# A change to a kernel

A Trainium2 kernel in Tile for eight cores. Each change is traced through the code before it is run; then its result is given, and at the end why.

## The inputs

From the reference program:

~~~python
kernel_name = 'mk_flamingo_gated_d1_seqx_r4_14b053'
~~~

The reference program's inputs, by name, type and shape, before any split over the cores:

~~~text
x: bfloat16 [32, 100, 256]
ctx_1024: bfloat16 [32, 361, 256]
g_xattn: bfloat16 [1]
g_ffn: bfloat16 [1]
L0_xattn_Wq: bfloat16 [256, 256]
L0_xattn_bq: bfloat16 [256]
L0_xattn_Wk: bfloat16 [256, 256]
L0_xattn_bk: bfloat16 [256]
L0_xattn_Wv: bfloat16 [256, 256]
L0_xattn_bv: bfloat16 [256]
L0_xattn_Wo: bfloat16 [256, 256]
L0_xattn_bo: bfloat16 [256]
L0_ffn_gate_weight: bfloat16 [8, 256]
L0_ffn_gate_bias: bfloat16 [8]
L0_ffn_up_weights: bfloat16 [8, 128, 256]
L0_ffn_down_weights: bfloat16 [8, 256, 128]
L0_ffn_shared_up_weight: bfloat16 [512, 256]
L0_ffn_shared_down_weight: bfloat16 [256, 512]
~~~

## The kernel

This version passes the check below.

~~~python
import numpy as np
import ml_dtypes
import concourse.tile as tile
from concourse import bass, mybir
BF = mybir.dt.bfloat16
F32 = mybir.dt.float32
ACT = mybir.ActivationFunctionType
ALU = mybir.AluOpType
AX = mybir.AxisListType
EIGHT = ("core_a", "core_b", "hbm")
GROUPS = [list(range(8))]
NB, SQ, SK, D, H = 4, 100, 361, 256, 16
KT = ((0, 121), (121, 120), (241, 120))
TT = ((0, 96), (96, 96), (192, 96), (288, 112))
def input_shard_spec():
    return {
        "x": (EIGHT, None, None),
        "ctx_1024": (EIGHT, None, None),
        "L0_ffn_up_weights": (EIGHT, None, None),
        "L0_ffn_down_weights": (EIGHT, None, None),
        "L0_ffn_shared_up_weight": (("core_a", "core_b"), "hbm"),
        "L0_ffn_shared_down_weight": ("hbm", ("core_a", "core_b")),
    }
def kernel(tc, ins, outs):
    nc = tc.nc
    out = outs[0].rearrange("b s d -> (b s) d").rearrange("(r t) d -> r t d", r=8)
    x = ins["x"].rearrange("b s d -> (b s) d")
    ctx = ins["ctx_1024"].rearrange("b s d -> (b s) d")
    ident_np = np.eye(128, dtype=np.float32).astype(ml_dtypes.bfloat16)
    p32 = np.arange(128) % 32
    mask_np = np.stack([(p32 < 16) * 0.25, (p32 >= 16) * 0.25], 1).astype(np.float32)
    ident_d = nc.inline_tensor(ident_np, name="ident_c")
    mask_d = nc.inline_tensor(mask_np, name="mask_c")
    with (
        tc.sbuf_pool(name="const", bufs=1) as cp,
        tc.sbuf_pool(name="work", bufs=2) as wp,
        tc.sbuf_pool(name="pp", bufs=3) as ppool,
        tc.psum_pool(name="scp", bufs=4) as scp,
        tc.psum_pool(name="avp", bufs=1) as avp,
        tc.psum_pool(name="gpp", bufs=3) as gpp,
    ):
        def gp(shape, dt=F32):
            return gpp.tile(shape, dt, name="gp", tag="gp")
        xall = cp.tile([128, 4, D], BF, name="xall")
        xq = cp.tile([100, 4, D], BF, name="xq")
        cg = [cp.tile([128, 3, D], BF, name=f"ctx{g}") for g in range(4)]
        wk, wq, wv, wo = (cp.tile([128, 2, D], BF, name=n) for n in ("wk", "wq", "wv", "wo"))
        ident = cp.tile([128, 128], BF, name="ident")
        mask = cp.tile([128, 2], F32, name="mask")
        bqk = cp.tile([128, 4], BF, name="bqk")
        gts = cp.tile([128, 2], BF, name="gts")
        gbias = cp.tile([128, 8], BF, name="gbias")
        wup = cp.tile([128, D], BF, name="wup")
        wdn = cp.tile([128, 2, 128], BF, name="wdn")
        wsu = cp.tile([128, 128], BF, name="wsu")
        wsd = cp.tile([128, 128], BF, name="wsd")
        gw = cp.tile([8, D], BF, name="gw")
        bvp = cp.tile([128, 2], BF, name="bvp")
        bor = cp.tile([1, D], BF, name="bor")
        def ctx_load(eng, g):
            if g < 3:
                eng.dma_start(out=cg[g][:], in_=ctx[g * 384:(g + 1) * 384, :].rearrange("(t p) d -> p t d", p=128))
            else:
                eng.dma_start(out=cg[3][:, 0:2, :], in_=ctx[1152:1408, :].rearrange("(t p) d -> p t d", p=128))
                eng.dma_start(out=cg[3][0:36, 2, :], in_=ctx[1408:1444, :])
        def w_load(eng, t, name):
            eng.dma_start(out=t[:], in_=ins[name].rearrange("(k p) d -> p k d", p=128))
        nc.sync.dma_start(out=xq[:, 0, :], in_=x[0:100, :])
        ctx_load(nc.scalar, 0)
        nc.scalar.preload_act_table_set("natural_log_exp_and_others")
        nc.sync.dma_start(out=ident[:], in_=ident_d[:, :])
        w_load(nc.sync, wk, "L0_xattn_Wk")
        w_load(nc.sync, wq, "L0_xattn_Wq")
        nc.gpsimd.dma_start(out=mask[:], in_=mask_d[:, :])
        nc.sync.dma_start(out=bqk[:, 2:4], in_=ins["L0_xattn_bk"].rearrange("(k p) -> p k", p=128))
        nc.sync.dma_start(out=bqk[:, 0:2], in_=ins["L0_xattn_bq"].rearrange("(k p) -> p k", p=128))
        w_load(nc.sync, wv, "L0_xattn_Wv")
        ctx_load(nc.sync, 1)
        nc.sync.dma_start(out=xq[:, 1:4, :], in_=x[100:400, :].rearrange("(t p) d -> p t d", p=100))
        nc.sync.dma_start(out=wup[:], in_=ins["L0_ffn_up_weights"].rearrange("e i h -> (e i) h"))
        nc.sync.dma_start(out=wdn[:], in_=ins["L0_ffn_down_weights"].rearrange("e (k p) i -> p (e k) i", p=128))
        nc.sync.dma_start(out=wsu[:], in_=ins["L0_ffn_shared_up_weight"][:, :])
        nc.sync.dma_start(out=wsd[:], in_=ins["L0_ffn_shared_down_weight"][:, :])
        ctx_load(nc.sync, 2)
        ctx_load(nc.sync, 3)
        for u in range(2):
            for c in range(2):
                r0 = c * 128 + u * 64
                nc.sync.dma_start(out=wo[c * 64:c * 64 + 64, u, :], in_=ins["L0_xattn_Wo"][r0:r0 + 64, :])
                nc.gpsimd.dma_start(out=bvp[c * 64:c * 64 + 64, u:u + 1], in_=ins["L0_xattn_bv"][r0:r0 + 64][:, None])
        nc.sync.dma_start(out=xall[:96, 0:3, :], in_=x[0:288, :].rearrange("(t p) d -> p t d", p=96))
        nc.sync.dma_start(out=xall[:112, 3, :], in_=x[288:400, :])
        nc.gpsimd.dma_start(out=bor[:], in_=ins["L0_xattn_bo"][None, :])
        nc.gpsimd.dma_start(out=gts[:, 0:1], in_=ins["g_xattn"][None, :].to_broadcast([128, 1]))
        nc.gpsimd.dma_start(out=gts[:, 1:2], in_=ins["g_ffn"][None, :].to_broadcast([128, 1]))
        nc.gpsimd.dma_start(out=gbias[:], in_=ins["L0_ffn_gate_bias"][None, :].to_broadcast([128, 8]))
        nc.gpsimd.dma_start(out=gw[:], in_=ins["L0_ffn_gate_weight"][:, :])
        ones = cp.tile([128, 2, 32], BF, name="ones")
        nc.vector.memset(ones[:], 0.0)
        nc.vector.memset(ones[:, 0, 0:16], 1.0)
        nc.vector.memset(ones[:, 1, 16:32], 1.0)
        onerow = cp.tile([1, 128], BF, name="onerow")
        nc.vector.memset(onerow[:], 1.0)
        vz = cp.tile([128, 12, 8, 64], BF, name="vz")
        vzu = vz[:].rearrange("p a h e -> p (a h e)").bitcast(mybir.dt.uint32)
        for j in range(4):
            nc.gpsimd.memset(vzu[:, j * 768:(j + 1) * 768], 0)
        epst = cp.tile([128, 1], F32, name="epst")
        nc.vector.memset(epst[:], 1e-5)
        sent = cp.tile([128, 4, 32], F32, name="sent")
        nc.gpsimd.memset(sent[:], 3.0e38)
        sfp = cp.tile([128, 4, 2, 8], F32, name="sfp")
        nc.gpsimd.memset(sfp[:], -3.0e38)
        def layernorm(src, n, dst):
            st = wp.tile([128, 6], F32, name="st", bufs=4)
            mv = wp.tile([128, 2], F32, name="mv", bufs=4)
            rs = wp.tile([128, 1], F32, name="rs", bufs=4)
            nc.vector.bn_stats(out=st[:n], in_=src)
            nc.vector.bn_aggr(out=mv[:n], in_=st[:n])
            nc.scalar.activation(rs[:n], mv[:n, 1:2], ACT.Ln, bias=epst[:n])
            nc.scalar.activation(rs[:n], rs[:n], ACT.Exp, scale=-0.5)
            nc.vector.tensor_scalar(out=dst, in0=src, scalar1=mv[:n, 0:1], scalar2=rs[:n], op0=ALU.subtract, op1=ALU.mult)
        tg = cp.tile([128, 2], F32, name="tg")
        xnT = cp.tile([128, 2, 400], BF, name="xnT")
        xns = [cp.tile([128, D], BF, name=f"xn{i}") for i in range(4)]
        qb = cp.tile([128, 2, 2, 400], BF, name="qb")
        def ln1_t(i):
            ps = gp([128, 2, 128], BF)
            for k in range(2):
                nc.tensor.transpose(ps[:, k, 0:100], xns[i][:100, k * 128:(k + 1) * 128], ident[:100, :100])
            nc.vector.tensor_copy(xnT[:, :, i * 100:i * 100 + 100], ps[:, :, 0:100])
        def qproj(lo, hi):
            for c in range(2):
                ps = gp([128, hi - lo])
                for k in range(2):
                    nc.tensor.matmul(ps[:], wq[:, k, c * 128:(c + 1) * 128], xnT[:, k, lo:hi], start=k == 0, stop=k == 1)
                nc.vector.scalar_tensor_tensor(
                    out=qb[:, c, :, lo:hi], in0=ps[:].unsqueeze(1).to_broadcast([128, 2, hi - lo]), scalar=bqk[:, c:c + 1],
                    in1=mask[:].unsqueeze(2).to_broadcast([128, 2, hi - lo]), op0=ALU.add, op1=ALU.mult)
        ctxT = cp.tile([128, 2, 1444], BF, name="ctxT")
        def ctx_group0():
            for k in range(2):
                ps = gp([128, 384], BF)
                for t in range(3):
                    nc.tensor.transpose(ps[:, t * 128:(t + 1) * 128], cg[0][:, t, k * 128:(k + 1) * 128], ident[:])
                if k == 0:
                    nc.vector.tensor_copy(ctxT[:, k, 0:384], ps[:])
                else:
                    nc.scalar.copy(ctxT[:, k, 0:384], ps[:])
        def ctx_group(g):
            w = 384 if g < 3 else 292
            ps = gp([128, 2, 384], BF)
            for t in range(3):
                n = min(128, w - t * 128)
                for k in range(2):
                    nc.tensor.transpose(ps[:, k, t * 128:t * 128 + n], cg[g][:n, t, k * 128:(k + 1) * 128], ident[:n, :n])
            nc.vector.tensor_copy(ctxT[:, :, g * 384:g * 384 + w], ps[:, :, 0:w])
        kT = cp.tile([128, 2, 1444], BF, name="kT")
        def kproj(b, c):
            if True:
                ps = gp([128, SK])
                for k in range(2):
                    nc.tensor.matmul(ps[:], wk[:, k, c * 128:(c + 1) * 128], ctxT[:, k, b * SK:(b + 1) * SK], start=k == 0, stop=k == 1)
                if c == 0 or b == 0:
                    nc.scalar.activation(kT[:, c, b * SK:(b + 1) * SK], ps[:], ACT.Identity, bias=bqk[:, 2 + c:3 + c])
                else:
                    nc.vector.tensor_scalar(out=kT[:, c, b * SK:(b + 1) * SK], in0=ps[:], scalar1=bqk[:, 2 + c:3 + c], scalar2=None, op0=ALU.add)
        def vproj(b, js):
            if True:
                ps = gp([128, len(js), D])
                for jj, j in enumerate(js):
                    k0, kn = KT[j]
                    for k in range(2):
                        nc.tensor.matmul(ps[:kn, jj, :], ctxT[:, k, b * SK + k0:b * SK + k0 + kn], wv[:, k, :], start=k == 0, stop=k == 1)
                kn = KT[js[0]][1]
                src = ps[:kn].rearrange("p j (h a d) -> p (j h) a d", h=8, a=2)
                dst = vz[:kn, b * 3 + js[0]:b * 3 + js[0] + len(js)].rearrange("p j h e -> p (j h) e")
                base = dst[:, :, 0:16]
                dst4 = bass.AP(tensor=base.tensor, offset=base.offset, ap=[base.ap[0], base.ap[1], [48, 2], base.ap[2]])
                nc.vector.tensor_copy(dst4, src)
        attnT = cp.tile([128, 2, 400], BF, name="attnT")
        live = {}
        def scores(m):
            b, j = m // 3, m % 3
            k0, kn = KT[j]
            scs = [scp.tile([128, 512], F32, name="sc") for _ in range(4)]
            p = ppool.tile([128, 4, 400], BF, name="p")
            for c in range(2):
                for i in range(4):
                    r = 32 * i
                    nc.tensor.matmul(
                        scs[i][:kn, c * 200:(c + 1) * 200],
                        kT[r:r + 32, c, b * SK + k0:b * SK + k0 + kn],
                        qb[r:r + 32, c, :, b * SQ:(b + 1) * SQ],
                        start=True, stop=True)
            for i in range(4):
                nc.scalar.activation(p[:kn, i], scs[i][:kn, 0:400], ACT.Exp)
            live[m] = p
        def avstep(m):
            b, j = m // 3, m % 3
            kn = KT[j][1]
            p = live.pop(m)
            if j == 0:
                live["av"] = avp.tile([128, 512], F32, name="av")
            av = live["av"]
            for u in range(2):
                for z in range(2):
                    for ab in range(2):
                        for c in range(2):
                            for i in range(2):
                                q = 32 * (2 * c + i)
                                o = av[q:q + 32, z * 256 + u * 100:z * 256 + u * 100 + 100]
                                w = vz[:kn, b * 3 + j, c * 4 + 2 * u + i, ab * 32:ab * 32 + 32] if z == 0 else ones[:kn, ab, :]
                                nc.tensor.matmul(o, w, p[:kn, 2 * u + i, c * 200 + ab * 100:c * 200 + ab * 100 + 100],
                                                 start=(j == 0 and u == 0 and z == 0 and ab == 0),
                                                 stop=(j == 2 and ab == 1), skip_group_check=True)
            if j == 2:
                lz = wp.tile([128, 200], F32, name="lz")
                rz = wp.tile([128, 200], F32, name="rz")
                nc.scalar.activation(lz[:], av[:, 256:456], ACT.Ln)
                nc.scalar.activation(rz[:], lz[:], ACT.Exp, scale=-1.0)
                nc.vector.tensor_tensor(out=attnT[:, :, b * SQ:(b + 1) * SQ], in0=av[:, 0:200].rearrange("p (u q) -> p u q", u=2),
                                        in1=rz[:].rearrange("p (u q) -> p u q", u=2), op=ALU.mult)
        fmine = cp.tile([128, 768], BF, name="fmine")
        fall = cp.tile([128, 8, 768], BF, name="fall")
        gT = cp.tile([128, 2, 8], BF, name="gT")
        bias = cp.tile([128, D], F32, name="bias")
        xb = cp.tile([128, 4, D], F32, name="xb")
        def ffn_weights():
            ps = gp([128, 768], BF)
            for k in range(2):
                nc.tensor.transpose(ps[:, k * 128:(k + 1) * 128], wup[:, k * 128:(k + 1) * 128], ident[:])
                nc.tensor.transpose(ps[:, 384 + k * 128:384 + (k + 1) * 128], wdn[:, k, :], ident[:])
            nc.tensor.transpose(ps[:, 256:384], wsu[:], ident[:])
            nc.tensor.transpose(ps[:, 640:768], wsd[:], ident[:])
            nc.vector.tensor_copy(fmine[:], ps[:])
            with tc.collective(replica_groups=GROUPS, shared_outs=[fall[:]], sems=1) as cc:
                inc = cc.remote_dma_broadcast_einops(fall[:], fmine[:], remote_sem=cc.sems[0], repeat="R p f -> S p R f")
                cc.wait_inc(cc.sems[0], 16, acquire=[fall[:]])
        def ffn_consts():
            ps = gp([128, 2, 8], BF)
            for k in range(2):
                nc.tensor.transpose(ps[:, k, :], gw[:, k * 128:(k + 1) * 128], ident[:8, :8])
            nc.vector.tensor_copy(gT[:], ps[:])
            bvb = cp.tile([128, 2, 128], BF, name="bvb")
            nc.vector.tensor_copy(bvb[:], bvp[:].unsqueeze(2).to_broadcast([128, 2, 128]))
            ps = gp([128, D])
            for u in range(2):
                nc.tensor.matmul(ps[:], bvb[:, u, :], wo[:, u, :], start=u == 0, stop=False)
            nc.tensor.matmul(ps[:], onerow[:], bor[:], start=False, stop=True)
            nc.vector.tensor_scalar(out=bias[:], in0=ps[:], scalar1=tg[:, 0:1], scalar2=None, op0=ALU.mult)
            for i, (t0, n) in enumerate(TT):
                nc.gpsimd.tensor_tensor(out=xb[:n, i, :], in0=xall[:n, i, :], in1=bias[:n], op=ALU.add)
        mine = cp.tile([128, 4, D], BF, name="mine")
        def ffn(i):
            t0, n = TT[i]
            ps = gp([128, D])
            for u in range(2):
                nc.tensor.matmul(ps[:n], attnT[:, u, t0:t0 + n], wo[:, u, :], start=u == 0, stop=u == 1)
            x1 = wp.tile([128, D], F32, name="x1", bufs=4)
            nc.vector.scalar_tensor_tensor(out=x1[:n], in0=ps[:n], scalar=tg[:n, 0:1], in1=xb[:n, i, :], op0=ALU.mult, op1=ALU.add)
            xn = wp.tile([128, D], BF, name="xn2")
            layernorm(x1[:n], n, xn[:n])
            yield
            ps = gp([128, 2, 128], BF)
            for k in range(2):
                nc.tensor.transpose(ps[:, k, 0:n], xn[:n, k * 128:(k + 1) * 128], ident[:n, :n])
            xT = wp.tile([128, 2, 128], BF, name="xT")
            nc.vector.tensor_copy(xT[:, :, 0:n], ps[:, :, 0:n])
            yield
            lg = gp([128, 8])
            for k in range(2):
                nc.tensor.matmul(lg[:n], xT[:, k, 0:n], gT[:, k, :], start=k == 0, stop=k == 1)
            sc = wp.tile([128, 8], F32, name="rsc")
            nc.scalar.activation(sc[:n], lg[:n], ACT.Exp, scale=-1.0)
            nc.vector.tensor_scalar(out=sc[:n], in0=sc[:n], scalar1=1.0, scalar2=None, op0=ALU.add)
            nc.vector.reciprocal(sc[:n], sc[:n])
            sf = sfp[:, i]
            nc.vector.tensor_tensor(out=sf[:n, :, 0:4], in0=sc[:n].rearrange("p (g e) -> p g e", g=2), in1=gbias[:n].rearrange("p (g e) -> p g e", g=2), op=ALU.add)
            t8 = wp.tile([128, 2, 8], F32, name="t8")
            for g in range(2):
                nc.vector.max(out=t8[:n, g, :], in_=sf[:n, g, :])
            gs = wp.tile([128, 2], F32, name="gs")
            nc.vector.tensor_tensor(out=gs[:n], in0=t8[:n, :, 0], in1=t8[:n, :, 1], op=ALU.add)
            mk = wp.tile([128, 8], F32, name="mk")
            for g in range(2):
                nc.vector.scalar_tensor_tensor(out=mk[:n, g * 4:g * 4 + 4], in0=gs[:n, 0:1].to_broadcast([n, 4]), scalar=gs[:n, 1:2],
                                               in1=sf[:n, g, 0:4], op0=ALU.is_ge if g == 0 else ALU.is_lt, op1=ALU.mult)
            m8 = sent[:, i]
            nc.vector.max(out=m8[:n, 0:8], in_=mk[:n])
            rp = wp.tile([128, 8], F32, name="rp")
            nc.vector.match_replace(out=rp[:n], in_to_replace=m8[:n].rearrange("p (a b) -> p a b", b=8)[:, :, 0:2], in_values=mk[:n], imm_value=-3.0e38)
            w8 = wp.tile([128, 8], F32, name="w8")
            ws = wp.tile([128, 1], F32, name="ws")
            nc.vector.scalar_tensor_tensor(out=w8[:n], in0=rp[:n], scalar=-3.0e38, in1=sc[:n], op0=ALU.is_equal, op1=ALU.mult, accum_out=ws[:n])
            nc.vector.tensor_scalar(out=ws[:n], in0=ws[:n], scalar1=1e-20, scalar2=0.4, op0=ALU.add, op1=ALU.mult)
            nc.vector.reciprocal(ws[:n], ws[:n])
            cw = wp.tile([128, 8], BF, name="cw")
            nc.vector.tensor_scalar(out=cw[:n], in0=w8[:n], scalar1=ws[:n], scalar2=None, op0=ALU.mult)
            rs = []
            for g in range(3):
                ps = gp([128, 4, 128])
                for e in range(4):
                    for k in range(2):
                        lw = fall[:, g * 4 + e, k * 128:(k + 1) * 128] if g < 2 else fall[:, 2 * e + k, 256:384]
                        nc.tensor.matmul(ps[:, e, 0:n], lw, xT[:, k, 0:n], start=k == 0, stop=k == 1)
                r = wp.tile([128, 4, 128], BF, name="r", bufs=6)
                nc.scalar.activation(r[:, :, 0:n], ps[:, :, 0:n], ACT.Relu)
                rr = wp.tile([128, 4, 128], BF, name="rr", bufs=6)
                eng = nc.vector if i == 3 else nc.gpsimd
                eng.tensor_tensor(out=rr[:, :, 0:n], in0=r[:, :, 0:n], in1=r[:, :, 0:n], op=ALU.mult)
                rs.append(rr)
                yield
            r2 = []
            for g in range(2):
                pc = gp([128, 4, 128])
                for e in range(4):
                    nc.tensor.matmul(pc[:, e, 0:n], cw[:n, g * 4 + e:g * 4 + e + 1].to_broadcast([n, 128]), ident[:n, :n], start=True, stop=True)
                t = wp.tile([128, 4, 128], BF, name="r2", bufs=4)
                nc.vector.tensor_tensor(out=t[:, :, 0:n], in0=rs[g][:, :, 0:n], in1=pc[:, :, 0:n], op=ALU.mult)
                r2.append(t)
            r2.append(rs[2])
            yield
            ps = gp([128, D])
            for gi, g in enumerate((2, 0, 1)):
                if gi == 1:
                    yield
                for e in range(4):
                    rw_ = fall[:, g * 4 + e, 384:640] if g < 2 else fall[:, 2 * e:2 * e + 2, 640:768]
                    nc.tensor.matmul(ps[:n], r2[g][:, e, 0:n], rw_, start=(gi == 0 and e == 0), stop=(gi == 2 and e == 3))
            nc.vector.scalar_tensor_tensor(out=mine[:n, i, :], in0=ps[:n], scalar=tg[:n, 1:2], in1=x1[:n], op0=ALU.mult, op1=ALU.add)
            yield
        gens = [ffn(i) for i in range(4)]
        F = lambda i: lambda: next(gens[i])
        C = lambda g: lambda: ctx_group(g)
        K = lambda b: lambda: (kproj(b, 0), kproj(b, 1))
        V = lambda b: lambda: (vproj(b, (0,)), vproj(b, (1, 2)))
        T = lambda i: lambda: ln1_t(i)
        W = lambda w: lambda: dmf(w)
        plan = [
            [K(1), ffn_weights, T(1), T(2), T(3)],
            [V(1), lambda: qproj(100, 400)],
            [C(2), W(512), ffn_consts],
            [K(2), W(512), F(0)],
            [V(2), W(256), F(0)],
            [F(0), C(3), F(0), F(0)],
            [K(3), F(1), F(0)],
            [V(3), F(0), F(1), F(0)],
            [F(1), F(1), F(1)],
            [W(512), F(2), F(1)],
            [F(1), F(2), F(1)],
            [F(2), F(2), F(2)],
            [F(3), W(1536), W(1024), F(3), W(256), F(3), F(2), F(3), F(3), F(2), F(2), W(1024), F(3), F(3), F(3)],
        ]
        with tc.manual_schedule(engines={mybir.EngineType.PE, mybir.EngineType.Activation, mybir.EngineType.DVE}):
            warm = cp.tile([128, 512], BF, name="warm")
            nc.vector.memset(warm[:], 0.0)
            wps = avp.tile([128, 512], F32, name="av")
            def dm(k, w=512):
                for _ in range(k):
                    nc.tensor.matmul(wps[:, 0:w], warm[:, 0:128], warm[:, 0:w], start=True, stop=True)
            dm(6)
            layernorm(xq[:, 0, :], 100, xns[0][:100])
            ctx_group0()
            ln1_t(0)
            dm(1)
            kproj(0, 0)
            kproj(0, 1)
            qproj(0, 100)
            dm(2)
            scores(0)
            vproj(0, (0,))
            vproj(0, (1, 2))
            ctx_group(1)
        with tc.manual_schedule(engines={mybir.EngineType.PE}):
            def dmf(w):
                ps = gp([128, 512])
                while w > 0:
                    k = min(w, 512)
                    nc.tensor.matmul(ps[:, 0:k], warm[:, 0:128], warm[:, 0:k], start=True, stop=True)
                    w -= k
            for i in range(1, 4):
                layernorm(xq[:, i, :], 100, xns[i][:100])
            nc.scalar.activation(tg[:], gts[:], ACT.Exp, scale=2.0)
            nc.vector.tensor_scalar(out=tg[:], in0=tg[:], scalar1=1.0, scalar2=None, op0=ALU.add)
            nc.vector.reciprocal(tg[:], tg[:])
            nc.vector.tensor_scalar(out=tg[:], in0=tg[:], scalar1=-2.0, scalar2=1.0, op0=ALU.mult, op1=ALU.add)
            for m in range(12):
                if m < 11:
                    scores(m + 1)
                avstep(m)
                for f in plan[m]:
                    f()
            for f in plan[12]:
                f()
        every = [cp.tile([128, 8, D], BF, name=f"every{i}") for i in range(4)]
        with tc.collective(replica_groups=GROUPS, shared_outs=[e[:] for e in every], sems=4) as cc:
            for i, (t0, n) in enumerate(TT):
                cc.remote_dma_broadcast_einops(every[i][:n], mine[:n, i, :], remote_sem=cc.sems[i], repeat="R p f -> S p R f")
            for i, (t0, n) in enumerate(TT):
                cc.wait_inc(cc.sems[i], 16, acquire=[every[i][:n]])
        for i, (t0, n) in enumerate(TT):
            nc.sync.dma_start(out=out[:, t0:t0 + n, :].rearrange("r p d -> p r d"), in_=every[i][:n])
~~~

## The check

Each version is built for the chip and then run in the instruction-level simulator with its race detector on. The run must end, and the outputs must be finite and agree with the reference within bounds. A version can fail by a data race, a semaphore race, a deadlock, NaN or inf, wrong values, a read of memory that it has not written, or a refusal by the build. The simulator fills memory that was never written with NaN and refuses most reads of bytes that still belong to an earlier tile. Tile gives a tile its slot at its first write; tiles of one tag take their slots in the order in which the code first writes them, while other ready work may be reordered; a deadlock over slots is found when the kernel is built.

## Change 1, to the kernel above

~~~diff
--- before.py
+++ after.py
@@ -105,6 +105,8 @@
         vzu = vz[:].rearrange("p a h e -> p (a h e)").bitcast(mybir.dt.uint32)
         for j in range(4):
             nc.gpsimd.memset(vzu[:, j * 768:(j + 1) * 768], 0)
+        one32 = cp.tile([128, 1], F32, name="one32")
+        nc.gpsimd.memset(one32[:], 1.0)
         epst = cp.tile([128, 1], F32, name="epst")
         nc.vector.memset(epst[:], 1e-5)
         sent = cp.tile([128, 4, 32], F32, name="sent")
@@ -219,8 +221,53 @@
                 rz = wp.tile([128, 200], F32, name="rz")
                 nc.scalar.activation(lz[:], av[:, 256:456], ACT.Ln)
                 nc.scalar.activation(rz[:], lz[:], ACT.Exp, scale=-1.0)
+                okm = wp.tile([128, 200], BF, name="okm")
+                cnt = wp.tile([128, 1], F32, name="cnt")
+                clip = wp.tile([128, 200], F32, name="clip")
+                nc.vector.tensor_scalar(out=clip[:], in0=lz[:], scalar1=40.0, scalar2=-40.0, op0=ALU.min, op1=ALU.max)
+                nc.vector.scalar_tensor_tensor(out=okm[:], in0=clip[:], scalar=1.0, in1=lz[:],
+                                               op0=ALU.mult, op1=ALU.is_equal, accum_out=cnt[:])
+                live["cnt"] = cnt
                 nc.vector.tensor_tensor(out=attnT[:, :, b * SQ:(b + 1) * SQ], in0=av[:, 0:200].rearrange("p (u q) -> p u q", u=2),
                                         in1=rz[:].rearrange("p (u q) -> p u q", u=2), op=ALU.mult)
+        def flag(b):
+            ps = gp([1, 1])
+            nc.tensor.matmul(ps[:], live.pop("cnt")[:], one32[:], start=True, stop=True)
+            fi = wp.tile([1, 1], mybir.dt.int32, name="fi")
+            nc.vector.tensor_copy(fi[:], ps[:])
+            live["fi"] = fi
+        def guard(b):
+            ok = nc.values_load(live.pop("fi")[:], engines=[mybir.EngineType.PE, mybir.EngineType.Activation, mybir.EngineType.DVE],
+                                min_val=0, max_val=25600)
+            with tc.If(ok < 30000):
+                exact_attention(b)
+        def exact_attention(b):
+            av = gp([128, 512])
+            qs = slice(b * SQ, (b + 1) * SQ)
+            for c in range(2):
+                for r4 in range(4):
+                    for ab in range(2):
+                        u, i = r4 // 2, r4 % 2
+                        r, q = 32 * r4, 32 * (2 * c + i)
+                        ps = gp([128, SK])
+                        nc.tensor.matmul(ps[:SQ], qb[r:r + 32, c, ab, qs], kT[r:r + 32, c, b * SK:(b + 1) * SK], start=True, stop=True)
+                        nm = wp.tile([SQ, 2], F32, name="nm")
+                        nc.vector.tensor_reduce(out=nm[:, 0:1], in_=ps[:SQ], axis=AX.X, op=ALU.max, negate=True)
+                        pe_ = wp.tile([SQ, SK], BF, name="pex")
+                        nc.scalar.activation(pe_[:], ps[:SQ], ACT.Exp, bias=nm[:, 0:1], accum_out=nm[:, 1:2])
+                        nc.vector.reciprocal(nm[:, 1:2], nm[:, 1:2])
+                        nc.vector.tensor_scalar(out=pe_[:], in0=pe_[:], scalar1=nm[:, 1:2], scalar2=None, op0=ALU.mult)
+                        pt = gp([128, 3, SQ], BF)
+                        pts = wp.tile([128, 3, SQ], BF, name="pts")
+                        for j, (k0, kn) in enumerate(KT):
+                            nc.tensor.transpose(pt[:kn, j, :], pe_[:, k0:k0 + kn], ident[:SQ, :SQ])
+                        nc.vector.tensor_copy(pts[:121, 0, :], pt[:121, 0, :])
+                        nc.vector.tensor_copy(pts[:120, 1:3, :], pt[:120, 1:3, :])
+                        for j, (k0, kn) in enumerate(KT):
+                            nc.tensor.matmul(av[q:q + 32, u * 100:u * 100 + 100], vz[:kn, b * 3 + j, c * 4 + r4, ab * 32:ab * 32 + 32],
+                                             pts[:kn, j, :], start=(u == 0 and ab == 0 and j == 0), stop=(ab == 1 and j == 2),
+                                             skip_group_check=True)
+            nc.vector.tensor_copy(attnT[:, :, qs], av[:, 0:200].rearrange("p (u q) -> p u q", u=2))
         fmine = cp.tile([128, 768], BF, name="fmine")
         fall = cp.tile([128, 8, 768], BF, name="fall")
         gT = cp.tile([128, 2, 8], BF, name="gT")
@@ -337,20 +384,22 @@
         V = lambda b: lambda: (vproj(b, (0,)), vproj(b, (1, 2)))
         T = lambda i: lambda: ln1_t(i)
         W = lambda w: lambda: dmf(w)
+        X = lambda b: lambda: flag(b)
+        G = lambda b: lambda: guard(b)
         plan = [
             [K(1), ffn_weights, T(1), T(2), T(3)],
             [V(1), lambda: qproj(100, 400)],
             [C(2), W(512), ffn_consts],
-            [K(2), W(512), F(0)],
+            [X(0), K(2), W(512), G(0), F(0)],
             [V(2), W(256), F(0)],
             [F(0), C(3), F(0), F(0)],
-            [K(3), F(1), F(0)],
+            [X(1), K(3), G(1), F(1), F(0)],
             [V(3), F(0), F(1), F(0)],
             [F(1), F(1), F(1)],
-            [W(512), F(2), F(1)],
+            [X(2), W(1024), G(2), F(2), F(1)],
             [F(1), F(2), F(1)],
             [F(2), F(2), F(2)],
-            [F(3), W(1536), W(1024), F(3), W(256), F(3), F(2), F(3), F(3), F(2), F(2), W(1024), F(3), F(3), F(3)],
+            [X(3), G(3), F(3), W(1536), W(1024), F(3), W(256), F(3), F(2), F(3), F(3), F(2), F(2), W(1024), F(3), F(3), F(3)],
         ]
         with tc.manual_schedule(engines={mybir.EngineType.PE, mybir.EngineType.Activation, mybir.EngineType.DVE}):
             warm = cp.tile([128, 512], BF, name="warm")
~~~

### Trace

1. Hunks in order.
 - A const tile `one32` [128,1] F32 with a Pool memset.
 - In `avstep` at j==2: `okm`, `cnt`, `clip` in `wp` (bufs=2), two DVE instructions, and `live["cnt"]`.
 - `flag`: a [1,1] PSUM tile of tag `gp`, one fp32 matmul, an int32 copy to `fi`.
 - `guard`: `values_load` on PE, Activation and DVE, then `tc.If(ok < 30000)`.
 - `exact_attention`: `gp` tiles `av`, `ps`, `pt`; `wp` tiles `nm`, `pex`, `pts`; it rewrites `attnT[:, :, qs]`.
 - `plan`: X and G entries in rows 3, 6, 9, 12; row 9's filler grows from W(512) to W(1024).

2. The counting instructions. `clip` is `lz` limited to [-40, 40]; the next instruction writes 1.0 where `clip` equals `lz` and sums 200 values into `cnt`. Both instructions take SBUF operands starting at partition 0, so the hazard of two SBUF inputs in different quadrants does not arise. `cnt` is F32, and a sum of at most 200 ones is exact. The accumulator form matches the shape used for `ws`. `okm` is written and never read, which needs no reader.

3. Bookkeeping in `live`. `avstep(2)`, `avstep(5)`, `avstep(8)`, `avstep(11)` store `cnt`. X(0) pops in plan[3], after `avstep(3)`, which stores none. X(1) pops in plan[6], X(2) in plan[9]. At m=11 `cnt` is stored, plan[11] has no X, and plan[12] pops it. Each `fi` is stored by X and popped by the G of the same row. Neither `cnt` nor `fi` is missing or overwritten before its pop.

4. `flag` operands. `cnt` [128,1] is stationary and `one32` [128,1] moving, both F32 in SBUF; the result is [1,1] in PSUM. All 128 rows of `cnt` are written, because `lz` covers 128 partitions, and `one32` is memset whole. DVE reads PSUM and writes int32 to SBUF; the value is at most 128*200 = 25600, equal to `max_val`.

5. What does the condition select? With `max_val=25600`, `ok < 30000` is true for every legal count. The exact path therefore runs for all four batches, and its values decide the check. Only PE, Activation and DVE instructions stand inside the block, exactly the engines that load the value.

6. Head indexing. In `avstep`, head (c, 2u+i, ab) reads `vz[..., c*4+2u+i, ab*32:...]` and writes quadrant 32*(2c+i), columns u*100. In the new code r4 = 2u+i, so `c*4 + r4` and `q = 32*(2*c+i)` agree. First trip c=0, r4=0, ab=0: rows 0..31, q=0, columns 0..99. Middle trip c=0, r4=3, ab=1: rows 96..127, u=1, i=1, q=32, columns 100..199, `vz` head 3. Last trip c=1, r4=3, ab=1: q=96, head 7. The scores use `qb` with ab's mask and 0.25 already in it, and `kT` with its bias, as `scores` does.

7. Softmax. The scores are [100, 361] in one bank: 361 fp32 are 1444 bytes. `nm[:, 0:1]` is the negated maximum and serves as bias; Exp writes `pex` and sums into `nm[:, 1:2]`, a different column. The reciprocal and the scale give normalised weights, so the Z columns of the old path are not needed. At least one exponent is 0, so the sum is at least 1 and the reciprocal is finite.

8. Transposes. `pt` is 3*100 bf16, 600 bytes; slots start at bytes 0, 200, 400, all 4-byte aligned with even runs of 100. The Trainium skill's PSUM page says a 2-byte transpose writes pairs as words, and aligned even runs land correctly. The copies read partitions 0..120 for j=0 and 0..119 for j=1,2; KT widths are 121, 120, 120, so every byte read was written. The `pts` rows used are `[:kn]`, also all written.

9. Does the `av` accumulation lose a sum? Quadrant q sees u=0 first: start at ab=0, j=0 clears the bits of bank × quadrant; the other five matmuls of columns 0..99 add. Then u=1 begins without start: its columns' bits are clear, so it overwrites, and five more add. In quadrant 0 the order is r4=0, then r4=2; r4=1 between them writes quadrant 32. The PSUM page's rule of `first_mm` only on the first matmul there is met. The groups close before the copy of `av[:, 0:200]`, and all four quadrants are filled by c=0,1 and i=0,1.

10. Slots. `scp` 4 + `avp` 1 + `gpp` 3 fill eight banks. Inside the block, first writes go `ps`, `pt`, `av`: three slots. On the second trip `ps` needs the slot freed by max and Exp, `pt` the one freed by its two copies; `av` keeps the third. Tile allocates from a free pool, so `av`'s long life does not stop the other two. Could an outer `gp` tile still be held? Only the final `ps` of `ffn` spans a yield, from next 7 to 8. At G(0) no generator has begun. At G(1) F(0) has made 5 steps; at G(2) F(1) has made 5; at G(3) F(2) has made 5 and F(1) has ended. None holds a slot; earlier `kproj` or `dmf` tiles are finished by instructions before the guard.

11. Consumers of `attnT`. F(0) reads columns 0..95 after G(0); F(1) reads 96..191 after G(1); F(2) reads 192..287 after G(2); F(3) reads 288..399 after G(3). The DVE rewrite follows the DVE multiply on the same tile, and Tile tracks that overlap.

12. Row tiles. The score matmuls use row tiles 0, 32, 64, 96, but each writes its own `ps`; reuse of that bank follows the readers' release. `av` is fed only by K of 120 or 121. The two-row-tile collision does not occur. The new SBUF is a few KiB against a kernel well below the limit.

13. Weighing. No lost accumulation, unwritten read or slot cycle was found. The riskiest access is `av`, held in one of three `gp` slots across the block while `ps` and `pt` cycle; the free-pool allocation and the absence of a half-finished `ffn` accumulation at each G close it. The residual risk is the builder's handling of a runtime `If` under manual scheduling with an always-true bound, which the Trainium skill does not say. The forecast is a pass, with the exact path replacing the first result by an equivalent one.

Verdict before the run: it passes the check (chance of passing: 70 in 100).

### Result

The version passed the check.

## Why change 1 passed

A near version deadlocked:

~~~text
concourse.bass_interp.DeadlockException: Deadlock detected!
Tile av_632 (needed by I-631, BassTileConditionalBlock from kernel.py::242) is waiting for a slot of tag 'av' (without tag= or offset=, a tile's tag is its name) of pool 'avp' (bufs=1); all of that tag's slots are held by av_572.
If the tiles on a line above must be live at the same time, raise bufs= for their tag or give some of them another tag.
Core 0, ins I-923, InstMatmult from kernel.py::306 deadlocked waiting for instruction I-921, InstTensorCopy from kernel.py::270 to complete in instruction I-923
[cut]
~~~

From that version to this one:

~~~diff
--- before.py
+++ after.py
@@ -106,6 +106,4 @@
         for j in range(4):
             nc.gpsimd.memset(vzu[:, j * 768:(j + 1) * 768], 0)
-        lim = cp.tile([128, 1], F32, name="lim")
-        nc.gpsimd.memset(lim[:], 40.0)
         one32 = cp.tile([128, 1], F32, name="one32")
         nc.gpsimd.memset(one32[:], 1.0)
@@ -226,6 +224,8 @@
                 okm = wp.tile([128, 200], BF, name="okm")
                 cnt = wp.tile([128, 1], F32, name="cnt")
-                nc.vector.scalar_tensor_tensor(out=okm[:], in0=lz[:], scalar=0.0, in1=lim[:].to_broadcast([128, 200]),
-                                               op0=ALU.abs_max, op1=ALU.is_le, accum_out=cnt[:])
+                clip = wp.tile([128, 200], F32, name="clip")
+                nc.vector.tensor_scalar(out=clip[:], in0=lz[:], scalar1=40.0, scalar2=-40.0, op0=ALU.min, op1=ALU.max)
+                nc.vector.scalar_tensor_tensor(out=okm[:], in0=clip[:], scalar=1.0, in1=lz[:],
+                                               op0=ALU.mult, op1=ALU.is_equal, accum_out=cnt[:])
                 live["cnt"] = cnt
                 nc.vector.tensor_tensor(out=attnT[:, :, b * SQ:(b + 1) * SQ], in0=av[:, 0:200].rearrange("p (u q) -> p u q", u=2),
@@ -243,5 +243,5 @@
                 exact_attention(b)
         def exact_attention(b):
-            av = avp.tile([128, 512], F32, name="av")
+            av = gp([128, 512])
             qs = slice(b * SQ, (b + 1) * SQ)
             for c in range(2):
~~~

The place most easily broken is the accumulator of `exact_attention`. Row 3 of `plan` runs G(0) after `avstep(3)`, and that call has already given batch 1 its tile: `if j == 0:` takes `av` from `avp`, declared with `bufs=1`. Batch 1 keeps that tile until `avstep(5)` reads `av[:, 256:456]` and `av[:, 0:200]`. Those Activation and DVE reads wait for the matmuls of `avstep(4)` and `avstep(5)`, which come after the conditional block in the PE order that the manual schedule fixes.

The near version took `av = avp.tile([128, 512], F32, name="av")` inside the block. Its message says that `av_632`, needed by a `BassTileConditionalBlock`, waits for tag 'av' of pool 'avp' (bufs=1), whose slot `av_572` holds. At G(0), the first block, `wps` and batch 0's tile have no access left behind the block, so the holder there is batch 1's tile: the block cannot start until it is freed, and its last accesses stand behind the block.

Here the line is `av = gp([128, 512])`. The tag `gp` has three slots. In the block `ps` and `pt` recycle two while `av` keeps one, and at each G no `gp` tile waits for a reader issued later.

The other two hunks change how the count is formed and drop `lim`; the message names neither.

On a chip. No chip run of this version is shown, and a pass in the simulator leaves that open.

The trace in hindsight. The forecast was right. Step 10 decided it: three `gp` slots for `ps`, `pt` and `av`, and no outer `gp` tile left open at a G. Its counts hold: at G(1), F(0) has made one step in each of rows 3 and 4 and three in row 5, which is 1+1+3 = 5. At G(2), F(1) has 1+1+3 = 5 and F(0) has finished 8; at G(3), F(2) has 1+1+3 = 5. The result settles step 13's doubt about an `If` under manual scheduling with an always-true bound. The trace did not name the one-slot `av` of `avp`, live across G(0), as the trap avoided.

To carry over. When a conditional block is placed in a fixed engine order, check for each tile first written inside it whether its tag's slots are held by a tile whose last reader comes after the block.
